# A change to a kernel

A Trainium2 kernel in raw Bass. Each change is traced through the code before it is run; then its result is given, and at the end why.

## The inputs

From the reference program:

~~~python
kernel_name = 'mk_conv_attn_hybrid_d2_conv_nhwc512_r4_e9dcb6'
~~~

The reference program's inputs, by name, type and shape:

~~~text
x: float32 [8, 48, 48, 128]
L0_conv_W_in: float32 [128, 512]
L0_conv_conv_k: float32 [3, 3, 1, 256]
L0_conv_W_xproj: float32 [256, 40]
L0_conv_W_dt: float32 [8, 256]
L0_conv_b_dt: float32 [256]
L0_conv_A_log: float32 [16]
L0_conv_Dskip: float32 [256]
L0_conv_W_dtN: float32 [256, 16]
L0_conv_b_dtN: float32 [16]
L0_conv_ln_g: float32 [256]
L0_conv_ln_b: float32 [256]
L0_conv_W_out: float32 [256, 128]
L0_conv_b_out: float32 [128]
L1_attn_norm_gamma: float32 [128]
L1_attn_w_qkv: float32 [384, 128]
L1_attn_w_out: float32 [128, 128]
L1_attn_out_gamma: float32 [128]
L1_ffn_Wg: float32 [128, 8]
L1_ffn_W1: float32 [8, 128, 384]
L1_ffn_W2: float32 [8, 384, 128]
L1_ffn_W3: float32 [8, 128, 384]
L1_ffn_b3: float32 [8, 384]
~~~

## The kernel

This version passes the check below. Parts that the changes do not touch are left out, as marked.

~~~python
from contextlib import ExitStack
import numpy as np
import concourse.bass as bass
from concourse import mybir
ALU = mybir.AluOpType
ACT = mybir.ActivationFunctionType
AX = mybir.AxisListType
F32 = mybir.dt.float32
BF16 = mybir.dt.bfloat16
U32 = mybir.dt.uint32
I32 = mybir.dt.int32
P = 128
B, H, W, D = 8, 48, 48, 128
L = H * W
DI, NS, RK = 256, 16, 8
HV = DI // P
T = 384
ROWS = T // W
NC = L // T
TT = T // P
NT = L // P
JB = P // NS
NB = DI // JB
QD = 4
# ... lines 25 to 36 stand in the diff
NSC = TOP * NT
TILE0, TILE_STEP, GATHER0 = NSC + 9, 3, 179
GB_ROWS = 6
UIN = 4
WS = 3
LOAD_LEAD = 8
LAG = 3
HS = 8
def constants():
    eye = np.eye(P, dtype=np.float32)
    idx = np.arange(P)
# ... lines 48 to 55 stand in the diff
    running = np.broadcast_to(np.tile((np.arange(NT) > 0).astype(np.float32), NE), (P, NE * NT))
# ... lines 57 to 63 stand in the diff
        def sb(name, shape, dt=F32):
            return ctx.enter_context(nc.sbuf_tensor(name, shape, dt))
        def psum(name):
            return ctx.enter_context(nc.psum_tensor(name, [P, 512], F32))
        eye, group, heads, mean = (sb(n, [P, P]) for n in ("eye", "group", "heads", "mean"))
# ... lines 69 to 75 stand in the diff
        w_b, w_c, w_n = (sb(n, [P, HV, P]) for n in ("w_b", "w_c", "w_n"))
        w_dtn = sb("w_dtn", [P, HV, NS])
        w_dt = sb("w_dt", [RK, DI])
        w_out = sb("w_out", [P, HV, D])
# ... lines 80 to 83 left out
        out_gamma = sb("out_gamma", [P, D])
        w_gate = sb("w_gate", [P, NE])
        w_exp = sb("w_exp", [P, WS, 3 * F + MF])
        b_dt, d_skip, ln_g, ln_b = (vecs[:, 2 * k:2 * k + 2] for k in range(4))
        b_dtn, decay_rate, eps_ln, norm_gamma = (vecs[:, k:k + 1] for k in (8, 9, 10, 11))
# ... lines 89 to 95 left out
        xc = sb("xc", [P, 3, HV, T])
        z_tmp = sb("z_tmp", [P, HV, T])
        sz = sb("sz", [P, 2, HV, T])
# ... lines 99 to 110 stand in the diff
        carry = sb("carry", [P, NB])
        prod = sb("prod", [P, HS, T])
        y = sb("y", [P, HV, T])
        y_sq = sb("y_sq", [P, HV, T])
# ... lines 115 to 128 left out
        owner = big_k[:, NE * NT * 7:NE * NT * 7 + NU * NE].rearrange("p (u e) -> p u e", e=NE)
        tile_expert, expert_of = sb("tile_expert", [P, NU]), sb("expert_of", [P, NU], I32)
        pos, row_of = sb("pos", [P, TOP, NT]), sb("row_of", [P, NSC], I32)
# ... lines 132 to 140 stand in the diff
        class Sem:
            def __init__(self, name, per, unit=1, first=0):
                self.sem = ctx.enter_context(nc.semaphore(name))
                self.per, self.unit, self.first = per, unit, first
            def at(self, i, k):
# ... lines 146 to 178 stand in the diff
            b, k = aux_of[name]
            return aux_free[b].sem, aux_free[b].at(i, k)
        def full(i, name):
            b, k = aux_of[name]
            return aux_full[b].sem, aux_full[b].at(i, k + 1)
        def read(i, name):
            b, k = aux_of[name]
            return aux_free[b].sem, aux_free[b].at(i, k + 1)
        def fills(name):
            return aux_full[aux_of[name][0]].sem
        def frees(name):
            return aux_free[aux_of[name][0]].sem
# ... lines 191 to 197 left out
        SC = NB * NC
        s_const = Sem("s_const", 0)
        s_half = Sem("s_half", 0)
        s_clear, s_setup, s_rate = Sem("s_clear", 0), Sem("s_setup", 0), Sem("s_rate", 0)
        s_x, s_xlast = Sem("s_x", 1, 16 * (NC - 1)), Sem("s_xlast", 1, 16)
        s_norm = Sem("s_norm", 1)
# ... lines 204 to 216 stand in the diff
        s_y = Sem("s_y", 2 * NC)
        s_ysq = Sem("s_ysq", NC)
# ... lines 219 to 234 left out
        s_added = Sem("s_added", TOP, first=1)
# ... lines 236 to 246 left out
        s_out = Sem("s_out", 1, 16, first=16)
# ... lines 248 to 252 left out
        u_in, u_t, u_out = tiles[:, 0:UIN], tiles[:, UIN:UIN + 3], tiles[:, UIN + 3:2 * UIN + 3]
# ... lines 254 to 259 stand in the diff
        PAIR = -4
        assert TILE0 + TILE_STEP * (NPAIR - 1) + PAIR + 2 < GATHER0 <= SC
        block = ctx.enter_context(nc.Block())
        n_const = 0
        N_INIT = 16 * -(-NU // NT)
        @block.sync
        def _(sp):
            nonlocal n_const
            loads = [
# ... lines 269 to 276 stand in the diff
                (w_dtn[:, :, :], a["w_dtn"].rearrange("(h p) n -> p h n", p=P)),
# ... lines 278 to 280 left out
                (w_qkv[:, :], a["w_qkv"]), (w_proj[:, :], a["w_proj"]), (out_gamma[:, :], a["out_gamma"].broadcast_to([P, D])),
                (w_gate[:, :], a["w_gate"]),
            ]
# ... lines 284 to 296 stand in the diff
                if u == 1:
                    sp.wait_ge(s_added.sem, s_added.at(j, 0))
                if u >= UIN:
                    sp.wait_ge(*full(j, f"pair{u - UIN}"))
                sp.dma_start(u_in[:, u % UIN, :], rows_in[P * u:P * u + P, :]).then_inc(s_uload[u % UIN].sem, 16)
            def store_tile(j, u):
                sp.wait_ge(*read(j, f"pair{u + LAG}"))
                sp.dma_start(rows_out[P * u:P * u + P, :], u_out[:, u % UIN, :]).then_inc(s_ostore[u % UIN].sem, 16)
# ... lines 305 to 312 stand in the diff
                                load_tile(j, u)
                        if tile_at(k, TILE_STEP * LAG + PAIR + 2) is not None:
                            store_tile(j, tile_at(k, TILE_STEP * LAG + PAIR + 2))
            sp.wait_ge(s_clear.sem, N_CLEAR)
            zeros = rows_in.rearrange("(k p) d -> p k d", p=P)
            for k in range(0, NU, NT):
                n = min(NT, NU - k)
                sp.dma_start(zeros[:, k:k + n, :], big_u[:, 0:n, :]).then_inc(s_init.sem, 16)
            sp.wait_ge(s_init.sem, N_INIT)
# ... lines 322 to 326 left out
        def _(pool):
# ... lines 328 to 331 left out
            pool.wait_ge(s_clear.sem, N_CLEAR)
# ... lines 333 to 370 left out
        def _(pe):
# ... lines 372 to 385 left out
            def group_norm(i):
                for k, name in enumerate(("gm", "gv")):
                    pe.wait_ge(*free(i, name))
                    pe.wait_ge(s_gn.sem, s_gn.at(i, k + 1))
                    pe.matmul(aux(name)[:, 0:1], group[:, :], gmv[:, 2 * k:2 * k + 1], start=True, stop=True).then_inc(fills(name), 1)
            def halves(i, name, lhs, rhs, rows=P, inputs=()):
                pe.wait_ge(*free(i, name))
                for x in other_bank(name, *inputs):
                    pe.wait_ge(*read(i, x))
# ... lines 395 to 397 left out
            def conv(i, c, hf, tap):
                use = f"conv{hf}{c}"
                if tap == 0:
                    pe.wait_ge(*free(i, use))
                dy, dx = tap // 3, tap % 3
                ins = pe.matmul(aux(use)[:, 0:T], w_conv[:, tap, P * hf:P * hf + P],
# ... lines 404 to 410 stand in the diff
                if name[:2] == "dt" and name[-1] in "01":
                    for x in other_bank(use, f"dtr{c}"):
                        pe.wait_ge(*read(i, x))
                    ins = pe.matmul(aux(use)[:, 0:T], w_dt[:, P * hf:P * hf + P], dt_r[:, :], start=True, stop=True)
                elif name[0] == "z":
# ... lines 416 to 425 stand in the diff
                ins.then_inc(fills(use), 1)
            def fold_quad(i, c, m):
# ... lines 428 to 430 left out
                pe.wait_ge(s_prod.sem, s_prod.at(i, NB * c + QD * (m + 1)))
# ... lines 432 to 435 left out
            def beside(i, c, n):
# ... lines 437 to 441 left out
                for name, at, dc in BESIDE:
                    if at == n and 0 <= c + dc < NC and dc != 2:
                        if dc == 1:
                            project(i, c + 1, name)
# ... lines 446 to 466 stand in the diff
            def finish(i, c, name):
                use = f"{name}{c}"
                pe.wait_ge(*free(i, use))
                if name == "mean":
# ... lines 471 to 475 left out
                if name != "out":
                    src = y if name == "mean" else y_sq
# ... lines 478 to 485 left out
                ins.then_inc(fills(use), 1)
            def attend_project(i):
# ... lines 488 to 500 left out
                for g in range(NT // 2):
# ... lines 502 to 505 left out
                    for k in range(2):
                        lhs = big_t[:, P * (2 * g + k):P * (2 * g + k + 1)]
# ... lines 508 to 588 left out
            def first(i, lo, hi):
# ... lines 590 to 630 left out
            for k in range(SC):
# ... lines 632 to 638 stand in the diff
            act.wait_ge(s_setup.sem, N_SETUP)
            act.wait_ge(s_half.sem, 1)
            act.wait_ge(s_init.sem, N_INIT)
            act.activation(y_rs[:, 0:1], decay_rate, ACT.Exp).then_inc(s_rate.sem, 1)
            act.wait_ge(s_rate.sem, 1)
            act.activation(decay_rate, y_rs[:, 0:1], ACT.Copy, scale=-1.0).then_inc(s_rate.sem, 1)
# ... lines 645 to 662 left out
            def root(j, buf):
# ... lines 664 to 666 left out
                act.activation(buf, buf, ACT.Exp, scale=-0.5).then_inc(s_root.sem, 1)
            def load(i, chunks):
                image = i.j + i.ahead if isinstance(i, Next) else i
                rows = a["x"][bass.ds(image, 1)].rearrange("o (k p) d -> p (o k) d", p=P)
                for c in chunks:
                    act.dma_start(x_tok[:, TT * c:TT * c + TT, :], rows[:, TT * c:TT * c + TT, :]).then_inc((s_xlast if c == NC - 1 else s_x).sem, 16)
            def load_last(i, before):
                act.wait_ge(*read(before, f"out{NC - 1}"))
                load(i, [NC - 1])
            def store(j):
                act.wait_ge(s_added.sem, s_added.at(j, TOP))
                act.dma_start(a["out"][bass.ds(j, 1)].rearrange("o (k p) d -> p (o k) d", p=P), acc).then_inc(s_out.sem, 16)
# ... lines 679 to 682 left out
            def group_norm(i):
                group_var = gmv[:, 5:6]
                act.wait_ge(*read(i, "gv"))
                link(i, act.activation(group_var, group_var, ACT.Ln))
                act.activation(group_var, group_var, ACT.Exp, scale=-0.5).then_inc(s_groot.sem, 1)
# ... lines 688 to 693 stand in the diff
                    act.wait_ge(s_prod.sem, s_prod.at(i, NB * (c - 1)))
# ... lines 695 to 707 stand in the diff
                    act.wait_ge(*read(i, f"dt1{c}"))
                    link(i, act.activation(dt_tmp[:, :, :], dt[:, :, :], ACT.Abs))
                elif k == 1:
                    link(i, act.activation(dt_tmp[:, :, :], dt_tmp[:, :, :], ACT.Exp, scale=-1.0))
                else:
                    act.activation(dt_tmp[:, :, :], dt_tmp[:, :, :], ACT.Ln, bias=1.0).then_inc(s_dtl.sem, 1)
            def tanh_z(i, c, hf):
                if c >= 1 and hf == 0:
# ... lines 716 to 734 stand in the diff
            def inverse_root(i, c, k):
                if k == 0:
                    evacuate(i, f"var{c}", y_rs[:, :], aux(f"var{c}")[:, 0:T], ACT.Ln, bias=eps_ln)
                else:
                    act.wait_ge(*read(i, f"var{c}"))
                    act.activation(y_rs[:, :], y_rs[:, :], ACT.Exp, scale=-0.5).then_inc(s_yrs.sem, 1)
            def affine(i, c):
                act.wait_ge(s_yn.sem, s_yn.at(i, c + 1))
                for hf in range(HV):
                    ins = act.activation(y[:, hf, :], y[:, hf, :], ACT.Identity, bias=ln_b[:, hf:hf + 1], scale=ln_g[:, hf:hf + 1])
# ... lines 745 to 754 stand in the diff
                    softplus(i, c, n - 6)
                if n == 13:
# ... lines 757 to 766 stand in the diff
                    tanh_z(i, c, 0)
# ... lines 768 to 776 left out
            def weights(j, k):
                u = tile_at(k, -3)
# ... lines 779 to 785 stand in the diff
            def experts(j, k):
                u = tile_at(k, 0)
                if u is not None:
                    act.wait_ge(*full(j, f"h{u}"))
                    if u >= 2:
                        act.wait_ge(*read(j, f"g{u - 2}"))
                    act.activation(silu[:, u % 2, :], aux(f"h{u}")[:, 0:F], ACT.Tanh, scale=0.5).then_inc(s_htanh.sem, 1)
                v = tile_at(k, PAIR + 1, NPAIR)
                if v is not None:
# ... lines 795 to 797 left out
                    act.wait_ge(*full(j, name))
                    if v < NU:
                        ins = act.activation(u_t[:, v % 3, :], aux(name)[:, 0:P], ACT.Copy)
                    if u >= 0:
                        ins = act.activation(u_out[:, u % UIN, :], aux(name)[:, P:2 * P], ACT.Copy)
                    ins.then_inc(frees(name), 1)
            def scan(i, c, j, following):
                for n in range(NB):
# ... lines 806 to 813 stand in the diff
                        act.wait_ge(*read(i, f"out{NC - 2}"))
# ... lines 815 to 832 left out
            def attend_project(i):
# ... lines 834 to 837 left out
                act.wait_ge(s_out.sem, s_out.at(i, 0))
                for g in range(NT // 2):
# ... lines 840 to 846 stand in the diff
                act.wait_ge(s_qsub.sem, s_qsub.at(i, 1))
                act.activation(qv[:, 0], qv[:, 0], ACT.Exp).then_inc(s_qexp.sem, 1)
# ... lines 849 to 857 left out
            def route(i):
# ... lines 859 to 862 left out
                act.activation(gw[:, 0, :], gw[:, 0, :], ACT.Exp).then_inc(s_topexp.sem, 1)
# ... lines 864 to 868 left out
            def first(i, lo, hi):
# ... lines 870 to 930 left out
            act.wait_ge(s_out.sem, 16 * (B + 1))
        @block.vector
        def _(dve):
            dve.wait_ge(s_const.sem, n_const)
            for k, (dst, src) in enumerate(((w_b, w_xp[:, :, RK:RK + NS]), (w_c, w_xp[:, :, RK + NS:RK + 2 * NS]), (w_n, w_dtn[:, :, :]))):
                for hf in range(HV):
                    dve.tensor_copy(dst[:, hf, :].rearrange("p (n j) -> p n j", j=JB),
                                    src[:, hf, :].unsqueeze(2).broadcast_to([P, NS, JB])).then_inc(s_setup.sem, 1)
            taps = state[:, 0:6, :].rearrange("p s t -> p (s t)").rearrange("p (k d) -> p k d", d=DI)
# ... lines 940 to 946 stand in the diff
            count = [0, 0]
# ... lines 948 to 955 left out
            def turn(i):
                for g in range(NC):
                    dve.wait_ge(*read(i, f"xT{g}"))
                    ins = dve.bn_stats(gst[:, g, :], gx[:, 1 + ROWS * g:1 + ROWS * g + ROWS, 1:1 + W])
                    link(i, ins)
            def group_norm(i):
                part = gst[:, :, :].rearrange("p g (s k) -> p (g s) k", k=3)
# ... lines 963 to 971 left out
                dve.wait_ge(*full(i, "gm"))
                dve.tensor_copy(gmv[:, 4:5], aux("gm")[:, 0:1]).then_inc(frees("gm"), 1)
                dve.wait_ge(*read(i, "gm"))
                link(i, dve.tensor_tensor(gmv[:, 3:4], gmv[:, 0:1], gmv[:, 4:5], ALU.subtract))
                dve.scalar_tensor_tensor(out=gmv[:, 2:3], in0=gmv[:, 3:4], scalar=gmv[:, 3:4], in1=gmv[:, 1:2],
                                         op0=ALU.mult, op1=ALU.add).then_inc(s_gn.sem, 1)
                dve.wait_ge(*full(i, "gv"))
                dve.tensor_scalar(gmv[:, 5:6], aux("gv")[:, 0:1], 1e-5, None, ALU.add).then_inc(frees("gv"), 1)
                dve.wait_ge(s_groot.sem, s_groot.at(i, 1))
                link(i, dve.scalar_tensor_tensor(out=gmv[:, 6:7], in0=gmv[:, 4:5], scalar=-1.0, in1=gmv[:, 5:6],
                                                 op0=ALU.mult, op1=ALU.mult))
# ... lines 983 to 1006 stand in the diff
                    dve.wait_ge(s_tanh.sem, s_tanh.at(i, 2 * c + hf + 1))
                    dve.scalar_tensor_tensor(out=sz[:, c % 2, hf, :], in0=z_tmp[:, hf, :], scalar=1.0, in1=aux(use)[:, 0:T],
                                             op0=ALU.add, op1=ALU.mult).then_inc(frees(use), 1)
            def skip(i, c, hf):
                dve.wait_ge(s_fold.sem, s_fold.at(i, NB // QD * c + 4 * (hf + 1)))
                dve.scalar_tensor_tensor(out=y[:, hf, :], in0=xc[:, c % 3, hf, :], scalar=d_skip[:, hf:hf + 1], in1=ps_y[:, 0:T],
                                         op0=ALU.mult, op1=ALU.add).then_inc(s_y.sem, 1)
            def finish(i, c, n):
# ... lines 1015 to 1017 left out
                if n == 8:
                    use = f"mean{c}"
                    dve.wait_ge(*full(i, use))
                    dve.wait_ge(s_y.sem, s_y.at(i, 2 * c + 2))
                    dve.tensor_tensor(y[:, :, :], y[:, :, :], both(aux(use)[:, 0:T]), ALU.subtract).then_inc(frees(use), 1)
                if n == 15:
                    dve.wait_ge(s_yrs.sem, s_yrs.at(i, c + 1))
                    dve.wait_ge(*read(i, f"mean{c}"))
# ... lines 1026 to 1029 left out
                if n == 22:
                    use = f"out{c}"
                    dve.wait_ge(*full(i, use))
                    tok = slice(TT * c, TT * c + TT)
                    dve.tensor_tensor(t1[:, tok, :].rearrange("p k d -> p (k d)"), aux(use)[:, 0:T],
# ... lines 1035 to 1047 stand in the diff
                    if j is not None:
                        experts(j, k)
# ... lines 1050 to 1063 stand in the diff
                        s0 = n % HS - QD + 1
                        link(i, dve.tensor_copy(carry[:, n - QD + 1:n + 1], state[:, s0:s0 + QD, T - 1]))
# ... lines 1066 to 1072 left out
            def stats(i, k, src, twice=False):
# ... lines 1074 to 1083 left out
                dve.tensor_scalar(r1[:, :], mv[:, :, 1], 1e-5, None, ALU.add).then_inc(s_var.sem, 1)
                roots[0] += 1
                dve.wait_ge(s_root.sem, s_root.at(i, roots[0]))
                if twice:
                    tie(i, dve.tensor_tensor(r2[:, :], mv[:, :, 1], r1[:, :], ALU.mult))
                    tie(i, dve.tensor_tensor(r2[:, :], r2[:, :], r1[:, :], ALU.mult))
                    dve.tensor_scalar(r2[:, :], r2[:, :], 1e-5, None, ALU.add).then_inc(s_var.sem, 1)
# ... lines 1091 to 1095 left out
            def normalise(i, k, src, dst):
                dve.wait_ge(s_coef.sem, s_coef.at(i, k + 1))
                for g in range(NC):
                    for t in range(TT * g, TT * g + TT):
                        ins = dve.tensor_scalar(dst[:, t, :], src[:, t, :], r1[:, t:t + 1], nb[:, t:t + 1], ALU.mult, ALU.add)
                    ins.then_inc(s_xn.sem, 1)
            def attend_start(i):
                dve.wait_ge(*read(i, f"out{NC - 1}"))
                stats(i, 0, t1, twice=True)
# ... lines 1105 to 1115 stand in the diff
                dve.wait_ge(s_kexp.sem, s_kexp.at(i, 1))
                tie(i, dve.reciprocal(k_col[:, 3:4], k_col[:, 1:2]))
                dve.wait_ge(s_qexp.sem, s_qexp.at(i, 1))
                tie(i, dve.tensor_reduce(q_sum[:, :], q, AX.X, ALU.add))
                tie(i, dve.reciprocal(q_max[:, :], q_sum[:, :]))
                dve.tensor_tensor(q, q, q_max[:, :].unsqueeze(2).broadcast_to([P, NT * NH, DH]), ALU.mult).then_inc(s_q.sem, 1)
                dve.wait_ge(*full(i, "ctx"))
                dve.tensor_tensor(ctx_t[:, :], aux("ctx")[:, 0:D], heads[:, :], ALU.mult).then_inc(frees("ctx"), 1)
# ... lines 1124 to 1130 stand in the diff
                normalise(i, 1, ao, ao)
                dve.wait_ge(s_xn.sem, s_xn.at(i, 2 * NC))
                tie(i, dve.tensor_tensor(ao, ao, out_gamma[:, :].unsqueeze(1).broadcast_to([P, NT, D]), ALU.mult))
                tie(i, dve.tensor_tensor(acc, t1[:, :, :], ao, ALU.add))
            def route(i):
                stats(i, 2, acc)
                normalise(i, 2, acc, big_u)
                dve.wait_ge(*full(i, "logit"))
# ... lines 1139 to 1141 left out
                ins.then_inc(frees("logit"), 1)
                dve.wait_ge(*read(i, "logit"))
                dve.tensor_tensor(gw[:, 0, :], top[:, :, 1], top[:, :, 0], ALU.subtract).then_inc(s_top.sem, 1)
# ... lines 1145 to 1211 left out
            def first(i, lo, hi):
# ... lines 1213 to 1246 left out
            route(j)
            sort(j)
# ... lines 1249 to 1255 stand in the diff
    from concourse import mybir as _mybir
    from concourse.bass_utils import run_bass_kernel_spmd as _run
    v = {k: _np.asarray(x) for k, x in v.items()}
    s, t, f = "L0_conv_", "L1_attn_", "L1_ffn_"
    halves = lambda x: x.reshape(HV, P).T
# ... lines 1261 to 1283 left out
~~~

## The check

Each version is built for the chip and then run in the instruction-level simulator with its race detector on. The run must end, and the outputs must be finite and agree with the reference within bounds. A version can fail by a data race, a semaphore race, a deadlock, NaN or inf, wrong values, a read of memory that it has not written, or a refusal by the build. The simulator fills memory that was never written with NaN and refuses most reads of bytes that still belong to an earlier tile. The race detector takes semaphore waits and drains, with what follows from them, as order. Queue order serves between TensorE's matmuls and transposes, except in the row-tile case below; on another engine it does not order a compute instruction's write after an earlier compute instruction's read, whatever the distance. It also counts as data races, when nothing orders them, two engines on one PSUM bank and 32-partition quadrant, reads included; two matmuls from different row tiles of one tiling mode into one bank and quadrant; and two Pool instructions in which different Q7 cores both read or both write the same 16 partitions, the cores being counted from each operand's start partition. A wait on an engine's compute instruction covers its earlier compute instructions. Most reads of SBUF or PSUM bytes last written under another tensor's name are refused, padding included.

## Change 1, to the kernel above

~~~diff
--- before.py
+++ after.py
@@ -25,12 +25,13 @@
 NH, DH = 8, 16
 NE, F = 8, 384
 MF = F // P
-PARTS = 3
-N_CLEAR, N_SETUP = 4, 17
+N_CLEAR, N_SETUP = 4, 16
 ACT_STEPS, DVE_STEPS = (13, 4), (63, 58)
+GROUPS = NC * NB // QD
+XS = 3
 BESIDE = (("dtr", 0, 1), ("dt0", 2, 1), ("dt1", 4, 1), ("C", 6, 1), ("mean", 8, -1), ("B", 10, 1), ("var", 12, -1),
           ("conv0", 13, 2), ("dtN", 17, 1), ("out", 21, -1), ("conv1", 23, 2), ("z0", 26, 1), ("z1", 28, 1))
-CONV_AT = ((13, 13, 13, 14, 14, 15, 15, 16, 16), (23, 23, 23, 24, 24, 24, 25, 25, 25))
+CONV_AT = ((13, 13, 13, 14, 14, 14, 15, 15, 15), (23, 23, 23, 24, 24, 24, 25, 25, 25))
 FOLD_LAG = 3
 TOP = 2
 NU = (TOP * L + NE * (P - 1)) // P
@@ -48,8 +49,6 @@
     group = (idx[:, None] // 4 == idx[None, :] // 4).astype(np.float32) / 4
     heads = (idx[:, None] // DH == idx[None, :] // DH).astype(np.float32)
     mean = np.full((P, P), 1.0 / DI, np.float32)
-    r = np.arange(32 * PARTS) % 32
-    copy = np.stack([(r[:, None] == JB * b + idx[None, :] % JB) for b in range(4)], 1)
     fold = np.stack([(JB * b + idx[:, None] % JB == np.arange(32)[None, :]) for b in range(4)], 1)
     iota = np.broadcast_to(np.arange(NU, dtype=np.float32), (P, NU))
     before = (idx[:, None] < idx[None, :]).astype(np.float32)
@@ -57,7 +56,7 @@
     return {
         "eye": eye, "group": group, "heads": heads, "mean": mean, "iota": np.ascontiguousarray(iota), "before": before,
         "full": np.ones((P, P), np.float32), "running": np.ascontiguousarray(running),
-        "copy": np.ascontiguousarray(copy.astype(np.float32)), "fold": np.ascontiguousarray(fold.astype(np.float32)),
+        "fold": np.ascontiguousarray(fold.astype(np.float32)),
     }
 def build(nc, a):
     with ExitStack() as ctx:
@@ -69,7 +68,6 @@
         before, full_ones = sb("before", [P, P]), sb("full_ones", [P, P])
         iota, running = sb("iota", [P, NU]), sb("running", [P, NE, NT])
         fold = sb("fold", [P, 4, 32])
-        copy = sb("copy", [32 * PARTS, 4, P], BF16)
         w_conv = sb("w_conv", [P, 9, DI])
         w_z = sb("w_z", [P, DI])
         w_xp = sb("w_xp", [P, HV, RK + 2 * NS])
@@ -99,12 +97,9 @@
         dt = sb("dt", [P, HV, T])
         dt_tmp = sb("dt_tmp", [P, HV, T])
         dt_r = sb("dt_r", [RK, T])
-        parts = sb("parts", [P, PARTS, HV, T], BF16)
-        rest = sb("rest", [P, HV, T])
-        x_stack = sb("x_stack", [32 * PARTS, 2, HV * QD, T], BF16)
-        dt_stack = sb("dt_stack", [32 * PARTS, 2, HV * QD, T], BF16)
+        x_rep = sb("x_rep", [P, XS, QD, T])
+        dt_rep = sb("dt_rep", [P, XS, QD, T])
         b_rep = sb("b_rep", [P, T])
-        db_rep = sb("db_rep", [P, 2, T])
         c_rep = sb("c_rep", [P, 2, T])
         inflow = sb("inflow", [P, 2, T])
         state = sb("state", [P, HS, T])
@@ -132,9 +127,9 @@
         where = sb("where", [P, NT, NE], U32)
         place = sb("place", [P, NT, NE])
         gw = sb("gw", [P, 4, NT])
-        ps_dt = [psum(n) for n in ("ps_dt0", "ps_dt1")]
-        ps_x, ps_y = psum("ps_x"), psum("ps_y")
-        ps_main, ps_h, ps_g, ps_sum = (psum(n) for n in ("ps_main", "ps_h", "ps_g", "ps_sum"))
+        ps_decay = [psum(n) for n in ("ps_decay0", "ps_decay1")]
+        ps_db = [psum(n) for n in ("ps_db0", "ps_db1")]
+        ps_y, ps_main, ps_h, ps_g = (psum(n) for n in ("ps_y", "ps_main", "ps_h", "ps_g"))
         class Next:
             def __init__(self, j, ahead=1):
                 self.j, self.ahead = j, ahead
@@ -146,33 +141,34 @@
                 if isinstance(i, Next):
                     return i.j * (self.per * self.unit) + (self.first + (i.ahead * self.per + k) * self.unit)
                 return i * (self.per * self.unit) + (self.first + k * self.unit)
-        banks = [ps_main, ps_h, ps_g, ps_sum]
-        MAIN, HB, GB, SB = range(4)
+        banks = [ps_main, ps_h, ps_g]
+        MAIN, HB, GB = range(3)
         scan_uses = [f"xT{g}" for g in range(NC)] + ["gm", "gv"]
         scan_uses += [f"conv{hf}0" for hf in range(HV)]
-        scan_uses += [f"{name}0" for name, n, dc in BESIDE if dc == 1 and n < 15]
+        scan_uses += [f"{name}0" for name, n, dc in BESIDE if name != "dtN" and dc == 1 and n < 15]
         scan_uses += [f"conv{hf}1" for hf in range(HV)]
-        scan_uses += [f"{name}0" for name, n, dc in BESIDE if dc == 1 and n >= 15]
+        scan_uses += [f"{name}0" for name, n, dc in BESIDE if name != "dtN" and dc == 1 and n >= 15]
         for c in range(NC):
-            scan_uses += [f"{name}{c + dc}" for name, n, dc in BESIDE if 0 <= c + dc < NC]
+            scan_uses += [f"{name}{c + dc}" for name, n, dc in BESIDE if name != "dtN" and 0 <= c + dc < NC]
         scan_uses += [f"{name}{NC - 1}" for name, n, dc in BESIDE if dc == -1]
         attn_uses = [f"xnT{g}" for g in range(NC)] + [f"kT{g}" for g in range(NC)] + [f"qv{g}" for g in range(NT // 2)]
         attn_uses += [f"ek{g}" for g in range(NC)] + ["ctx", "ctx2"] + [f"qT{g}" for g in range(NC)]
         attn_uses += [f"ao{g}" for g in range(NC)] + [f"uT{g}" for g in range(NC)] + ["logit", "rank"]
         placed = [(name, MAIN) for name in scan_uses]
-        placed += [(name, (HB, GB, SB)[n % 3]) for n, name in enumerate(attn_uses)]
+        placed += [(name, (HB, GB)[n % 2]) for n, name in enumerate(attn_uses)]
         NPAIR = NU + LAG
-        placed += [(f"pair{v}", SB) for v in range(NPAIR)]
+        placed += [("pair0", GB), ("pair1", GB)]
         for u in range(NU):
-            placed += [(f"h{u}", HB), (f"g{u}", GB)]
+            placed += [(f"h{u}", HB), (f"g{u}", GB), (f"pair{u + 2}", GB)]
+        placed += [(f"pair{NU + 2}", GB)]
         aux_of = {}
-        aux_per = [0] * 4
+        aux_per = [0] * 3
         for name, b in placed:
             aux_of[name] = (b, aux_per[b])
             aux_per[b] += 1
-        bank_names = ("main", "h", "g", "sum")
-        aux_full = [Sem(f"{bank_names[b]}_full", aux_per[b]) for b in range(4)]
-        aux_free = [Sem(f"{bank_names[b]}_free", aux_per[b], first=1) for b in range(4)]
+        bank_names = ("main", "h", "g")
+        aux_full = [Sem(f"{bank_names[b]}_full", aux_per[b]) for b in range(3)]
+        aux_free = [Sem(f"{bank_names[b]}_free", aux_per[b], first=1) for b in range(3)]
         def aux(name):
             return banks[aux_of[name][0]]
         def free(i, name):
@@ -204,13 +200,13 @@
         s_tanh = Sem("s_tanh", 2 * NC)
         s_dtl = Sem("s_dtl", NC)
         s_dt = Sem("s_dt", NC)
-        s_hi, s_rest, s_mid, s_lo = (Sem(n, 2 * NC) for n in ("s_hi", "s_rest", "s_mid", "s_lo"))
-        s_xstack = Sem("s_xstack", NC, 16 * PARTS * QD)
-        s_dtstack = Sem("s_dtstack", NC, 16 * PARTS * QD)
-        s_dtrep = Sem("s_dtrep", SC)
+        s_xdram = Sem("s_xdram", NC, 16 * QD)
+        s_dtdram = Sem("s_dtdram", NC, 16 * QD)
+        s_rep = [Sem(f"s_rep{b}", GROUPS // XS, 32) for b in range(XS)]
         s_decay = Sem("s_decay", SC)
-        s_xrep = Sem("s_xrep", SC)
-        s_xread = Sem("s_xread", SC, first=1)
+        s_inflow = Sem("s_inflow", SC)
+        s_dtn = Sem("s_dtn", NC)
+        s_db = Sem("s_db", NC)
         s_state = Sem("s_state", SC)
         s_prod = Sem("s_prod", SC)
         s_fold = Sem("s_fold", SC // QD)
@@ -254,6 +250,8 @@
         gathered = (big_u[:, :, :], big_k[:, :].rearrange("p (k d) -> p k d", d=D))
         rows_in = nc.dram_tensor("rows_in", [NU * P, D], F32, kind="Internal").ap()
         rows_out = nc.dram_tensor("rows_out", [NU * P, D], F32, kind="Internal").ap()
+        x_dram = nc.dram_tensor("x_dram", [3, HV, 32, QD * T], F32, kind="Internal").ap()
+        dt_dram = nc.dram_tensor("dt_dram", [2, HV, 32, QD * T], F32, kind="Internal").ap()
         def tile_at(k, shift, n=NU):
             u, r = divmod(k - TILE0 - shift, TILE_STEP)
             return u if r == 0 and 0 <= u < n else None
@@ -269,8 +267,6 @@
                 (eye[:, :], a["eye"]), (group[:, :], a["group"]), (heads[:, :], a["heads"]), (mean[:, :], a["mean"]),
                 (iota[:, :], a["iota"]), (before[:, :], a["before"]), (full_ones[:, :], a["full"]),
                 (running[:, :, :], a["running"].rearrange("p (e t) -> p e t", e=NE)), (fold[:, :, :], a["fold"]),
-                (prod[0:32 * PARTS, 0:2, 0:256].rearrange("p s t -> p s t"),
-                 a["copy"].rearrange("p (s b) m -> p s (b m)", s=2)),
                 (y[:, 0, 0:DI], a["w_in"][:, 0:DI]), (w_z[:, :], a["w_in"][:, DI:2 * DI]),
                 (state[:, 0:6, :].rearrange("p s t -> p (s t)"), a["conv_k"].broadcast_to([P, 9 * DI])),
                 (w_xp[:, :, :], a["w_xp"].rearrange("(h p) n -> p h n", p=P)),
@@ -284,13 +280,29 @@
             for dst, src in loads:
                 sp.dma_start(dst, src).then_inc(s_const.sem, 16)
             n_const = 16 * len(loads)
-            def stack(i, c, k):
-                s_full, dst_of = ((s_xstack, x_stack), (s_dtstack, dt_stack))[k]
-                sp.wait_ge(s_lo.sem, s_lo.at(i, 2 * c + k + 1))
-                for part in range(PARTS):
-                    for q in range(QD):
-                        dst = dst_of[32 * part:32 * part + 32, c % 2].rearrange("p (h q) t -> p h q t", q=QD)[:, :, q, :]
-                        sp.dma_start(dst, parts[32 * q:32 * q + 32, part]).then_inc(s_full.sem, 16)
+            def rows_of(dram, q):
+                return dram[:, :, T * q:T * q + T].rearrange("h r t -> r h t")
+            def spread_x(i, c):
+                sp.wait_ge(*read(i, f"conv1{c}"))
+                for q in range(QD):
+                    sp.dma_start(rows_of(x_dram[c % 3], q), xc[32 * q:32 * q + 32, c % 3]).then_inc(s_xdram.sem, 16)
+            def spread_dt(i, c):
+                sp.wait_ge(s_dt.sem, s_dt.at(i, c + 1))
+                for q in range(QD):
+                    if q == 1:
+                        sp.wait_ge(s_xdram.sem, s_xdram.at(i, c + 1))
+                    sp.dma_start(rows_of(dt_dram[c % 2], q), dt[32 * q:32 * q + 32, :, :]).then_inc(s_dtdram.sem, 16)
+            def repeat(i, j, g):
+                c, m = divmod(g, NB // QD)
+                h, b = divmod(m, QD)
+                slot = g % XS
+                copies = lambda dram: dram[h, JB * b:JB * b + JB, :].unsqueeze(0).broadcast_to([NS, JB, QD * T])
+                if j is not None or g >= XS:
+                    sp.wait_ge(s_state.sem, s_state.at(i, QD * (g - XS + 1)))
+                sp.dma_start(x_rep[:, slot].rearrange("p q t -> p (q t)"), copies(x_dram[c % 3])).then_inc(s_rep[slot].sem, 16)
+                if m == 0:
+                    sp.wait_ge(s_dtdram.sem, s_dtdram.at(i, c + 1))
+                sp.dma_start(dt_rep[:, slot].rearrange("p q t -> p (q t)"), copies(dt_dram[c % 2])).then_inc(s_rep[slot].sem, 16)
             def load_tile(j, u):
                 if u == 0:
                     sp.wait_ge(s_scatter.sem, s_scatter.at(j, NSC))
@@ -305,8 +317,16 @@
             def image(i, j):
                 for k in range(-NB, SC):
                     c, n = k // NB + 1, k % NB
-                    if i is not None and c < NC and n in (7, 20):
-                        stack(i, c, 0 if n == 7 else 1)
+                    if i is not None:
+                        if k < 0 and n in (0, 16):
+                            spread_x(i, 0 if n == 0 else 1)
+                        if 0 <= k and c + 1 < NC and n == 26:
+                            spread_x(i, c + 1)
+                        if c < NC and n == 15:
+                            spread_dt(i, c)
+                        g = (k + 2 * QD) // QD
+                        if k % QD == 0 and 0 <= g < GROUPS:
+                            repeat(i, j, g)
                     if j is not None:
                         for u in range(NU):
                             if k == max(TILE0 + TILE_STEP * u + PAIR - LOAD_LEAD, NSC):
@@ -404,7 +424,17 @@
                                 gx[:, ROWS * c + dy:ROWS * c + dy + ROWS, dx:dx + W], start=tap == 0, stop=tap == 8)
                 if tap == 8:
                     ins.then_inc(fills(use), 1)
+            def drift(i, c):
+                pe.wait_ge(s_dt.sem, s_dt.at(i, c + 1))
+                if not isinstance(i, int) or c >= 2:
+                    pe.wait_ge(s_inflow.sem, s_inflow.at(i, NB * (c - 1)))
+                for h in range(HV):
+                    ins = pe.matmul(ps_db[c % 2][:, 0:T], w_n[:, h, :], dt[:, h, :], start=h == 0, stop=h == HV - 1)
+                ins.then_inc(s_dtn.sem, 1)
             def project(i, c, name):
+                if name == "dtN":
+                    drift(i, c)
+                    return
                 use = f"{name}{c}"
                 hf = int(name[-1]) if name[-1] in "01" else 0
                 pe.wait_ge(*free(i, use))
@@ -416,10 +446,8 @@
                     ins = pe.matmul(aux(use)[:, 0:T], w_z[:, P * hf:P * hf + P],
                                     gx[:, ROWS * c + 1:ROWS * c + 1 + ROWS, 1:1 + W], start=True, stop=True)
                 else:
-                    if name == "dtN":
-                        pe.wait_ge(s_dt.sem, s_dt.at(i, c + 1))
-                    lhs = {"B": w_b, "C": w_c, "dtr": w_xp[:, :, 0:RK], "dtN": w_n}[name]
-                    rhs = dt if name == "dtN" else xc[:, c % 3]
+                    lhs = {"B": w_b, "C": w_c, "dtr": w_xp[:, :, 0:RK]}[name]
+                    rhs = xc[:, c % 3]
                     rows = RK if name == "dtr" else P
                     for h in range(HV):
                         ins = pe.matmul(aux(use)[0:rows, 0:T], lhs[:, h, :], rhs[:, h, :], start=h == 0, stop=h == HV - 1)
@@ -446,21 +474,10 @@
                         else:
                             finish(i, c - 1, name)
             def scan(i, c, j):
-                par = c % 2
-                pe.wait_ge(s_dtstack.sem, s_dtstack.at(i, c + 1))
-                pe.wait_ge(s_xstack.sem, s_xstack.at(i, c + 1))
                 for n in range(NB):
                     k = NB * c + n
-                    hf, b, q = n // 16, n % 16 // 4, n % 4
-                    pe.wait_ge(s_xread.sem, s_xread.at(i, k))
-                    pe.matmul(ps_x[:, 0:T], copy[:, b, :], x_stack[:, par, QD * hf + q, :],
-                              start=True, stop=True).then_inc(s_xrep.sem, 1)
                     if j is not None:
                         experts(j, k)
-                    if j is not None or k >= 2:
-                        pe.wait_ge(s_state.sem, s_state.at(i, k - 1))
-                    pe.matmul(ps_dt[n % 2][:, 0:T], copy[:, b, :], dt_stack[:, par, QD * hf + q, :],
-                              start=True, stop=True).then_inc(s_dtrep.sem, 1)
                     if n % QD == FOLD_LAG and k >= QD:
                         fold_quad(i, (k - QD) // NB, (n // QD - 1) % (NB // QD))
                     beside(i, c, n)
@@ -632,7 +649,7 @@
                 experts(j, k)
         @block.scalar
         def _(act):
-            for s in (s_added, *aux_free, s_xread, s_out):
+            for s in (s_added, *aux_free, s_out):
                 act.sem_inc(s.sem, s.first)
             act.wait_ge(s_const.sem, n_const)
             act.wait_ge(s_clear.sem, N_CLEAR)
@@ -688,6 +705,7 @@
             def copy_conv(i, c, hf):
                 if c >= 3:
                     act.wait_ge(s_y.sem, s_y.at(i, 2 * (c - 3) + 2))
+                    act.wait_ge(s_xdram.sem, s_xdram.at(i, c - 2))
                 evacuate(i, f"conv{hf}{c}", xc[:, c % 3, hf, :], aux(f"conv{hf}{c}")[:, 0:T])
             def copy_C(i, c):
                 if c >= 2:
@@ -695,13 +713,14 @@
                 evacuate(i, f"C{c}", c_rep[:, c % 2, :], aux(f"C{c}")[:, 0:T])
             def copy_B(i, c):
                 if c >= 1:
-                    act.wait_ge(*read(i, f"dtN{c - 1}"))
+                    act.wait_ge(s_db.sem, s_db.at(i, c))
                 evacuate(i, f"B{c}", b_rep[:, :], aux(f"B{c}")[:, 0:T])
             def copy_dtr(i, c):
                 evacuate(i, f"dtr{c}", dt_r[:, :], aux(f"dtr{c}")[0:RK, 0:T])
             def add_bias(i, c, hf):
                 if c >= 1 and hf == 0:
-                    act.wait_ge(s_rest.sem, s_rest.at(i, 2 * c))
+                    act.wait_ge(s_dtdram.sem, s_dtdram.at(i, c))
+                    act.wait_ge(s_dtn.sem, s_dtn.at(i, c))
                 evacuate(i, f"dt{hf}{c}", dt[:, hf, :], aux(f"dt{hf}{c}")[:, 0:T], ACT.Identity, bias=b_dt[:, hf:hf + 1])
             def softplus(i, c, k):
                 if k == 0:
@@ -716,19 +735,6 @@
                     act.wait_ge(*read(i, f"z1{c - 1}"))
                 act.wait_ge(*full(i, f"z{hf}{c}"))
                 act.activation(z_tmp[:, hf, :], aux(f"z{hf}{c}")[:, 0:T], ACT.Tanh, scale=0.5).then_inc(s_tanh.sem, 1)
-            def first_part(i, c, k):
-                if k:
-                    act.wait_ge(s_dt.sem, s_dt.at(i, c + 1))
-                    act.wait_ge(s_xstack.sem, s_xstack.at(i, c + 1))
-                else:
-                    act.wait_ge(*read(i, f"conv1{c}"))
-                    if c:
-                        act.wait_ge(s_dtstack.sem, s_dtstack.at(i, c))
-                src = dt if k else xc[:, c % 3]
-                act.activation(parts[:, 0], src[:, :, :], ACT.Copy).then_inc(s_hi.sem, 1)
-            def second_part(i, c, k):
-                act.wait_ge(s_rest.sem, s_rest.at(i, 2 * c + k + 1))
-                act.activation(parts[:, 1], rest[:, :, :], ACT.Copy).then_inc(s_mid.sem, 1)
             def square(i, c):
                 act.wait_ge(*read(i, f"mean{c}"))
                 act.activation(y_sq[:, :, :], y[:, :, :], ACT.Square).then_inc(s_ysq.sem, 1)
@@ -745,10 +751,7 @@
                 ins.then_inc(s_yaff.sem, 1)
             def project(i, c, n):
                 if n == 1:
-                    first_part(i, c, 0)
                     copy_dtr(i, c)
-                if n == 4:
-                    second_part(i, c, 0)
                 if n in (3, 5):
                     add_bias(i, c, (n - 3) // 2)
                 if n in (6, 7):
@@ -757,10 +760,6 @@
                     softplus(i, c, 2)
                 if n == 11:
                     copy_B(i, c)
-                if n == 15:
-                    first_part(i, c, 1)
-                if n == 18:
-                    second_part(i, c, 1)
                 if n == 7:
                     copy_C(i, c)
                 if n == 27:
@@ -779,7 +778,7 @@
                 if u is not None:
                     e = act.value_load(expert_of[0:1, u:u + 1], min_val=0, max_val=NE - 1)
                     if u < WS:
-                        act.wait_ge(aux_free[SB].sem, aux_free[SB].at(j, 0))
+                        act.wait_ge(*free(j, "pair0"))
                     else:
                         act.wait_ge(*full(j, f"pair{u - WS + LAG}"))
                     act.dma_start(w_exp[:, u % WS, :], a["w_exp"][bass.ds(e, 1)].rearrange("o p f -> p (o f)")).then_inc(s_w[u % WS].sem, 16)
@@ -806,8 +805,12 @@
                     k = NB * c + n
                     if j is not None and k == 0:
                         sort(j)
-                    act.wait_ge(s_dtrep.sem, s_dtrep.at(i, k + 1))
-                    act.activation(ps_dt[n % 2][:, 0:T], ps_dt[n % 2][:, 0:T], ACT.Exp, scale=decay_rate).then_inc(s_decay.sem, 1)
+                    g, q = divmod(k, QD)
+                    if q == 0:
+                        act.wait_ge(s_rep[g % XS].sem, s_rep[g % XS].at(i, g // XS + 1))
+                    if j is not None or k >= 2:
+                        act.wait_ge(s_state.sem, s_state.at(i, k - 1))
+                    act.activation(ps_decay[n % 2][:, 0:T], dt_rep[:, g % XS, q, :], ACT.Exp, scale=decay_rate).then_inc(s_decay.sem, 1)
                     if j is not None:
                         weights(j, k)
                     if c == NC - 1 and n == 24 and following is not None:
@@ -840,7 +843,7 @@
                     evacuate(i, f"qv{g}", qv[:, :, 2 * g:2 * g + 2, :].rearrange("p w k d -> p k w d"),
                              aux(f"qv{g}")[:, :].rearrange("p (k w d) -> p k w d", k=2, w=2))
             def attend_context(i):
-                for g in (NC - 3, NC - 2, NC - 1):
+                for g in (NC - 2, NC - 1):
                     act.wait_ge(*read(i, f"kT{g}"))
                 act.wait_ge(s_kmax.sem, s_kmax.at(i, 1))
                 act.activation(big_k[:, :], big_k[:, :], ACT.Exp, bias=k_col[:, 0:1], accum_out=k_col[:, 1:2]).then_inc(s_kexp.sem, 1)
@@ -940,7 +943,6 @@
             for tap in range(9):
                 dve.tensor_tensor(w_conv[:, tap, :], y[:, 0, 0:DI], taps[:, tap, :], ALU.mult).then_inc(s_setup.sem, 1)
             dve.tensor_scalar(w_qkv[:, :], w_qkv[:, :], norm_gamma, None, ALU.mult).then_inc(s_setup.sem, 1)
-            dve.tensor_copy(copy[:, :, :].rearrange("p (s b) m -> p s (b m)", s=2), prod[0:32 * PARTS, 0:2, 0:256]).then_inc(s_setup.sem, 1)
             dve.wait_ge(s_clear.sem, N_CLEAR)
             dve.wait_ge(s_setup.sem, N_SETUP)
             dve.tensor_scalar(vecs[:, 4:8], vecs[:, 4:8], 0.5, None, ALU.mult).then_inc(s_half.sem, 1)
@@ -983,24 +985,15 @@
                 inner = gx[:, 1:1 + H, 1:1 + W]
                 dve.tensor_scalar(inner, inner, gmv[:, 5:6], gmv[:, 6:7], ALU.mult, ALU.add).then_inc(s_norm.sem, 1)
             def project(i, c, n):
-                if n in (2, 16):
-                    k = 0 if n == 2 else 1
-                    src = dt if k else xc[:, c % 3]
-                    dve.wait_ge(s_hi.sem, s_hi.at(i, 2 * c + k + 1))
-                    dve.tensor_tensor(rest[:, :, :], src[:, :, :], parts[:, 0], ALU.subtract).then_inc(s_rest.sem, 1)
-                if n in (6, 19):
-                    k = 0 if n == 6 else 1
-                    dve.wait_ge(s_mid.sem, s_mid.at(i, 2 * c + k + 1))
-                    dve.tensor_tensor(parts[:, 2], rest[:, :, :], parts[:, 1], ALU.subtract).then_inc(s_lo.sem, 1)
                 if n == 14:
                     dve.wait_ge(s_dtl.sem, s_dtl.at(i, c + 1))
                     dve.scalar_tensor_tensor(out=dt[:, :, :], in0=dt[:, :, :], scalar=0.0, in1=dt_tmp[:, :, :],
                                              op0=ALU.max, op1=ALU.add).then_inc(s_dt.sem, 1)
                 if n == 18:
-                    use = f"dtN{c}"
-                    dve.wait_ge(*full(i, use))
-                    dve.scalar_tensor_tensor(out=db_rep[:, c % 2, :], in0=aux(use)[:, 0:T], scalar=b_dtn, in1=b_rep[:, :],
-                                             op0=ALU.add, op1=ALU.mult).then_inc(frees(use), 1)
+                    dve.wait_ge(s_dtn.sem, s_dtn.at(i, c + 1))
+                    dve.wait_ge(*read(i, f"B{c}"))
+                    dve.scalar_tensor_tensor(out=ps_db[c % 2][:, 0:T], in0=ps_db[c % 2][:, 0:T], scalar=b_dtn, in1=b_rep[:, :],
+                                             op0=ALU.add, op1=ALU.mult).then_inc(s_db.sem, 1)
                 if n in (27, 30):
                     hf = 0 if n == 27 else 1
                     use = f"z{hf}{c}"
@@ -1035,13 +1028,15 @@
                                       x_tok[:, tok, :].rearrange("p k d -> p (k d)"), ALU.add).then_inc(frees(use), 1)
             def inflows(i, c, n):
                 k = NB * c + n
-                dve.wait_ge(s_xrep.sem, s_xrep.at(i, k + 1))
+                g, q = divmod(k, QD)
+                if q == 0:
+                    dve.wait_ge(s_rep[g % XS].sem, s_rep[g % XS].at(i, g // XS + 1))
                 if k >= 2:
                     dve.wait_ge(s_state.sem, s_state.at(i, k - 1))
-                dve.tensor_tensor(inflow[:, n % 2, :], ps_x[:, 0:T], db_rep[:, c % 2, :], ALU.mult).then_inc(s_xread.sem, 1)
+                dve.tensor_tensor(inflow[:, n % 2, :], x_rep[:, g % XS, q, :], ps_db[c % 2][:, 0:T], ALU.mult).then_inc(s_inflow.sem, 1)
             def scan(i, c, j):
                 if c == 0:
-                    dve.wait_ge(*read(i, f"dtN{c}"))
+                    dve.wait_ge(s_db.sem, s_db.at(i, c + 1))
                     inflows(i, c, 0)
                 for n in range(NB):
                     k = NB * c + n
@@ -1050,14 +1045,14 @@
                     if n + 1 < NB:
                         inflows(i, c, n + 1)
                     elif c + 1 < NC:
-                        dve.wait_ge(*read(i, f"dtN{c + 1}"))
+                        dve.wait_ge(s_db.sem, s_db.at(i, c + 2))
                         inflows(i, c + 1, 0)
-                    dve.wait_ge(s_xread.sem, s_xread.at(i, k + 1))
+                    dve.wait_ge(s_inflow.sem, s_inflow.at(i, k + 1))
                     dve.wait_ge(s_decay.sem, s_decay.at(i, k + 1))
                     if k >= HS:
                         dve.wait_ge(s_prod.sem, s_prod.at(i, k - HS + 1))
                     init = carry[:, n:n + 1] if c else 0.0
-                    dve.tensor_tensor_scan(state[:, n % HS, :], ps_dt[n % 2][:, 0:T], inflow[:, n % 2, :], init,
+                    dve.tensor_tensor_scan(state[:, n % HS, :], ps_decay[n % 2][:, 0:T], inflow[:, n % 2, :], init,
                                            ALU.mult, ALU.add).then_inc(s_state.sem, 1)
                     if n % QD == QD - 1:
                         dve.wait_ge(s_state.sem, s_state.at(i, k + 1))
@@ -1105,11 +1100,11 @@
                 normalise(i, 0, t1, big_u)
             def attend_context(i):
                 q = qv[:, 0].rearrange("p k (h d) -> p (k h) d", d=DH)
-                for g in (NC - 3, NC - 2, NC - 1):
+                for g in (NC - 2, NC - 1):
                     dve.wait_ge(*read(i, f"kT{g}"))
                 tie(i, dve.tensor_reduce(k_col[:, 2:3], big_k[:, :], AX.X, ALU.max))
                 dve.tensor_scalar(k_col[:, 0:1], k_col[:, 2:3], -1.0, None, ALU.mult).then_inc(s_kmax.sem, 1)
-                for g in (NT // 2 - 3, NT // 2 - 2, NT // 2 - 1):
+                for g in (NT // 2 - 2, NT // 2 - 1):
                     dve.wait_ge(*read(i, f"qv{g}"))
                 tie(i, dve.tensor_reduce(q_max[:, :], q, AX.X, ALU.max))
                 dve.tensor_tensor(q, q, q_max[:, :].unsqueeze(2).broadcast_to([P, NT * NH, DH]), ALU.subtract).then_inc(s_qsub.sem, 1)
@@ -1124,7 +1119,7 @@
                 dve.wait_ge(*full(i, "ctx2"))
                 dve.tensor_scalar(ctx_o[:, :], aux("ctx2")[:, 0:D], k_col[:, 3:4], DH ** -0.5, ALU.mult, ALU.mult).then_inc(frees("ctx2"), 1)
             def attend_norm(i):
-                for g in (NC - 3, NC - 2, NC - 1):
+                for g in (NC - 2, NC - 1):
                     dve.wait_ge(*read(i, f"ao{g}"))
                 ao = big_k[:, :].rearrange("p (k d) -> p k d", d=D)
                 stats(i, 1, ao)
@@ -1249,7 +1244,7 @@
             for k in range(GATHER0 + NSC + GB_ROWS + 1):
                 experts(j, k)
 _ORDER = ["x", "w_in", "conv_k", "w_xp", "w_dt", "w_dtn", "w_out", "b_out", "vecs", "norm_gamma", "w_qkv", "w_proj",
-          "out_gamma", "w_gate", "w_exp", "before", "full", "running", "eye", "group", "heads", "mean", "iota", "copy", "fold"]
+          "out_gamma", "w_gate", "w_exp", "before", "full", "running", "eye", "group", "heads", "mean", "iota", "fold"]
 def kernel(**v):
     import numpy as _np
     import concourse.bacc as _bacc
~~~

### Trace

1. Hunks in order.
 - Constants: PARTS goes, N_SETUP 17→16, GROUPS = 6·32/4 = 48, XS = 3, conv0 taps move to steps 13–15.
 - SBUF: copy, parts, rest, x_stack, dt_stack and db_rep go; x_rep and dt_rep [P,3,4,384] arrive.
 - PSUM: ps_dt, ps_x and ps_sum become ps_decay×2 and ps_db×2, with three aux banks.
 - Use lists: dtN leaves MAIN, attention uses alternate HB/GB, pairs join GB.
 - Semaphores: s_xdram, s_dtdram, s_rep[3], s_inflow, s_dtn and s_db replace the split, stack and xrep ones.
 - DRAM: x_dram (3 slots) and dt_dram (2 slots).
 - SP: spread_x, spread_dt, repeat. PE: drift, leaner scan. ACT: decay from dt_rep, changed waits. DVE: db and inflow in new places, fewer attention waits.

2. Space. Removed: 1024+4608+3072+12288+12288+3072 = 36352 B. Added: 2·18432 = 36864 B. Growth is 512 B. PSUM was 2+2+4 = 8 banks and is 2+2+4 = 8. Semaphores fall on balance.

3. N_SETUP: 3·2 copies, 9 taps, one w_qkv: 16. n_const follows `len(loads)`, so the dropped load is counted.

4. Does the DRAM layout give the same channels? spread writes x_dram[h, r, 384q+t] = x[h, 32q+r, t]. repeat takes rows 8b..8b+7 and repeats them 16 times, so partition 8n+j holds channel 32q+8b+j. The old `copy` picked row 8b + idx%8 of quadrant q, the same channel. With n = 4m+q, h = m//4, b = m%4, step 17 gives m=4, h=1, b=0, q=1; the old formula gives hf=1, b=0, q=1. Equal, and fp32 copies are exact.

5. Is the DMA operand legal? Destination [128,1536], source [16,8,1536] with a zero step: element counts agree, in the same order, and the source rather than the destination repeats, which the Trainium skill's DMA page allows. Differing ranks are a small builder risk that no printed line settles.

6. Are the DRAM reads ordered after the writes? spread_dt(c) sits at n=15 and before q=1 waits `s_xdram.at(i, c + 1)`; repeat for group 8c falls at k = 32c−8, which is n=24, so later. The x read is covered. The dt read at m==0 waits `s_dtdram.at(i, c + 1)` just before. Those are full counts of four DMAs (64), and a DMA's data has landed only at the full count, as the skill says.

7. Can two chunks mix counts on s_xdram? spread_x(0) at k=−32, complete by the wait at k=−17, spread_x(1) at k=−16. In the middle, spread_x(cc+2) at 32cc+26 follows the wait for chunk cc+1 at 32cc+15. One batch is in flight at a time. s_dtdram is waited for at n=24 before the next n=15. Clean.

8. DRAM overwrite: spread_x(cc+2) reuses chunk cc−1's slot; SP has by then waited `s_state` for 32cc+24, so every repeat of cc−1 was consumed. spread_dt(cc+1) at 32cc+15 reuses cc−1's slot after state 32cc+12. On the next image, slots 0 and 1 of x at k=−32 and −16 held chunks 3 and 4; the last repeat, g=47 at k=180, waited state 180, past chunk 4 (160). dt slot 1 at k=15 follows state 12 of the new image.

9. Rep slots: group g waits 4(g−2) scans; the old tenant g−3 ends at scan 4(g−3)+3. Scan k waits both s_inflow and s_decay, so DVE and ACT reads are over. Across images 48%3 = 0; g=0 waits −8 relative, scans 0..183, and group 45 ends at 183. s_rep counts 16·32 per image; each wait needs both DMAs, and the next pair on that slot is gated by state.

10. Could SP stall the scan for ever? At step k it issues g = k/4+2 and waits for state k. At k=15 it waits s_dt(2), made at DVE step 14; groups through 5 (steps to 23) are already issued. At n=26 it waits conv1's evacuation, with groups covering steps to n=35. store_tile waits a pair that ACT takes one step earlier. load_tile's pair was issued some four steps before. No cycle in what is printed.

11. ps_decay: ACT at k writes bank n%2 after `s_state.at(i, k - 1)`, so scan k−2 is done; scan k−1 reads the other bank. The first image skips k=0,1, which have no earlier reader.

12. ps_db: drift(c) waits `s_inflow.at(i, NB * (c - 1))`, ending chunk c−2, same bank. On a Next image, c=0 waits −32, which ends chunk 4 (bank 0); c=1 waits 0, which ends chunk 5 (bank 1). DVE rewrites in place after s_dtn and B's evacuation, and inflows cross chunks after s_db. Each DVE instruction has one PSUM tensor input: ps_db with b_rep, x_rep with ps_db, ps_decay with inflow. fp32 writes to PSUM are legal.

13. Waits lost with the split blocks. dt: add_bias waits s_dtdram and s_dtn of the previous chunk; s_dtdram implies s_dt, which also covers dt_tmp. xc: copy_conv waits s_y and s_xdram.at(c−2), the spread of c−3. skip's read of xc: DVE's s_rep wait reaches conv1 through SP's waits. b_rep: copy_B waits s_db. For c=0 of a Next image, s_rep waits on ACT cover the spreads, and s_state covers drift and db.

14. GB sharing. Order is pair0, pair1, g0, pair2, g1, pair3 … pair(NU+1), pair(NU+2): NU+3 pairs, all placed. ACT takes pair v at TILE0+3v−3, so PE's pair v at PAIR lies at TILE0+3v−4: pair u+2 at 3u+2, pair u+1 at 3u−1. g_u beside h_u at 3u or 3u+1 fits between. free() then counts every earlier use of the bank, so DVE's g read and ACT's pair read never meet a PE write. Could g_{u+1} block h_{u+1}, which ACT awaits before freeing pair u+2? Only if PE issued g first; those lines are left out and h precedes g in the list.

15. attn waits: with two banks the last two uses touch both banks, e.g. kT4 at index 10 (HB) and kT5 at 11 (GB); earlier uses are covered since PE writes a bank only after its previous free. `free(j, "pair0")` is reached after attention. rank at index 48 stays in HB, before h0.

16. conv0 occupies MAIN over 13–15 with no other MAIN use between var at 12 and out at 21, dtN having gone. Nothing breaks.

17. Forecast: no printed fault stands. The riskiest new access is the repeat DMA into a rep slot, closed by `s_state.at(i, QD * (g - XS + 1))`; remaining doubt lies in the unseen PE expert order and the DMA's differing ranks. A pass is expected.

Verdict before the run: it passes the check (chance of passing: 75 in 100).

### Result

The version passed the check. It also gave the right result on a Trainium2 chip.

## Why change 1 passed

A near version failed with a semaphore race:

~~~text
SemaphoreRace: SP (I-96) waits for semaphore $117 s_xdram >= 64, which can be met by SP (I-81) (incremented it to 16), SP (I-82) (incremented it to 32), SP (I-83) (incremented it to 48), SP (I-84) (incremented it to 64) and also by SP (I-86) (incremented it to 80), SP (I-87) (incremented it to 96), SP (I-88) (incremented it to 112), SP (I-89) (incremented it to 128): on hardware the wait may pass after either.
~~~

From that version to this one (the hunks that bear on the fault; 3 others are left out):

~~~diff
--- before.py
+++ after.py
@@ -282,29 +281,27 @@
                 sp.dma_start(dst, src).then_inc(s_const.sem, 16)
             n_const = 16 * len(loads)
-            def spread(c, src, dram, s_full):
-                for q in range(QD):
-                    rows = dram[:, :, T * q:T * q + T].rearrange("h r t -> r h t")
-                    sp.dma_start(rows, src[32 * q:32 * q + 32, :, :]).then_inc(s_full.sem, 16)
+            def rows_of(dram, q):
+                return dram[:, :, T * q:T * q + T].rearrange("h r t -> r h t")
             def spread_x(i, c):
                 sp.wait_ge(*read(i, f"conv1{c}"))
-                spread(c, xc[:, c % 3], x_dram[c % 3], s_xdram)
+                for q in range(QD):
+                    sp.dma_start(rows_of(x_dram[c % 3], q), xc[32 * q:32 * q + 32, c % 3]).then_inc(s_xdram.sem, 16)
             def spread_dt(i, c):
                 sp.wait_ge(s_dt.sem, s_dt.at(i, c + 1))
-                spread(c, dt, dt_dram[c % 2], s_dtdram)
+                for q in range(QD):
+                    if q == 1:
+                        sp.wait_ge(s_xdram.sem, s_xdram.at(i, c + 1))
+                    sp.dma_start(rows_of(dt_dram[c % 2], q), dt[32 * q:32 * q + 32, :, :]).then_inc(s_dtdram.sem, 16)
             def repeat(i, j, g):
                 c, m = divmod(g, NB // QD)
                 h, b = divmod(m, QD)
                 slot = g % XS
+                copies = lambda dram: dram[h, JB * b:JB * b + JB, :].unsqueeze(0).broadcast_to([NS, JB, QD * T])
+                if j is not None or g >= XS:
+                    sp.wait_ge(s_state.sem, s_state.at(i, QD * (g - XS + 1)))
+                sp.dma_start(x_rep[:, slot].rearrange("p q t -> p (q t)"), copies(x_dram[c % 3])).then_inc(s_rep[slot].sem, 16)
                 if m == 0:
-                    sp.wait_ge(s_xdram.sem, s_xdram.at(i, c + 1))
                     sp.wait_ge(s_dtdram.sem, s_dtdram.at(i, c + 1))
-                if j is not None or g >= XS:
-                    sp.wait_ge(s_decay.sem, s_decay.at(i, QD * (g - XS + 1)))
-                sp.dma_start(dt_rep[:, slot].rearrange("p q t -> p (q t)"),
-                             dt_dram[c % 2, h, JB * b:JB * b + JB, :].unsqueeze(0).broadcast_to([NS, JB, QD * T])).then_inc(s_dtrep[slot].sem, 16)
-                if j is not None or g >= XS:
-                    sp.wait_ge(s_inflow.sem, s_inflow.at(i, QD * (g - XS + 1)))
-                sp.dma_start(x_rep[:, slot].rearrange("p q t -> p (q t)"),
-                             x_dram[c % 3, h, JB * b:JB * b + JB, :].unsqueeze(0).broadcast_to([NS, JB, QD * T])).then_inc(s_xrep[slot].sem, 16)
+                sp.dma_start(dt_rep[:, slot].rearrange("p q t -> p (q t)"), copies(dt_dram[c % 2])).then_inc(s_rep[slot].sem, 16)
             def load_tile(j, u):
                 if u == 0:
@@ -322,5 +319,5 @@
                     c, n = k // NB + 1, k % NB
                     if i is not None:
-                        if k < 0 and n in (0, 15):
+                        if k < 0 and n in (0, 16):
                             spread_x(i, 0 if n == 0 else 1)
                         if 0 <= k and c + 1 < NC and n == 26:
~~~

The delicate place is the shared count `s_xdram`: each `spread_x` adds 64 in four DMAs, and a wait for one chunk is sound only if the next chunk's increments are ordered after that wait or after the increments it counts.

In the near version `if k < 0 and n in (0, 15)` put chunk 1's spread at k=-17, ahead of that step's `spread_dt`. SP's wait for chunk 0 stood only in `repeat` under `if m == 0`, first at k=-8. Eight DMAs could then meet it. The message says so: I-96 waits for 64, which I-81 to I-84 or I-86 to I-89 can meet. The counts 16 to 64 are the semaphore's first four DMAs, which are chunk 0's, and 80 to 128 are the next four, chunk 1's. Later chunks were already apart: wait at 32c+24, next spread at 32c+26.

Here `spread_dt(i, 0)` at k=-17 holds `sp.wait_ge(s_xdram.sem, s_xdram.at(i, c + 1))`, and `n in (0, 16)` issues chunk 1 at k=-16, after it on SP. Later, chunk c+1 is waited for at 32c+15 and chunk c+2 is spread at 32c+26. By the code's order either edit alone leaves both chunks in flight (not run).

The rule is in the message and in the Trainium skill's DMA page: with two DMAs in flight on one semaphore, a wait can pass before the earlier has landed.

The trace in hindsight. Step 7 decided it: spread at k=-32, wait at k=-17, next spread at k=-16, then 32cc+15 before 32cc+26; the recount agrees, and the near version's race is what that order excludes. Steps 8 and 9 recount too: state 180 for group 47, and 184 scans covering group 45, which ends at scan 183.

The pass settles step 5's doubt about the differing ranks of the `repeat` DMA. It also settles step 14's fear that an early g matmul would stall the h one: no deadlock occurred. Step 14 rested on left-out PE lines for where the pair and g matmuls are issued, and step 10 closed only over printed lines.

To carry over. When successive DMA batches share one counting semaphore, check, in the prologue as well as the steady loop, that the wait for one batch's full count precedes the issue of the next batch, or that the next batch's increments are ordered after the ones that wait counts.
